# A change to a kernel

A Trainium2 kernel in Tile for eight cores. Each change is traced through the code before it is run; then its result is given, and at the end why.

## The inputs

From the reference program:

~~~python
kernel_name = 'mk_adj_resnorm_d2_adj_r2_2b12ed'
_drawn_inputs = setup_float32
def setup_float32(seed: int=0):
    np.random.seed(seed)
    _w = jnp.asarray
    def _rec_inputs():
        import jax
        import jax.numpy as jnp
        _gk = jax.random.key(0)
        x = -0.000929 + 1 * jax.random.normal(jax.random.fold_in(_gk, 1), (2048, 128), jnp.float32)
        _w = (1.0 + jnp.arange(2048, dtype=jnp.float32)) ** (-0.5)
        _w = _w / _w.mean()
        _pij = jnp.clip(0.000976562 * _w[:, None] * _w[None, :], 0.0, 1.0)
        _a = jax.random.uniform(jax.random.fold_in(_gk, 2), (2048, 2048)) < _pij
        _a = jnp.logical_or(_a, jnp.eye(2048, dtype=bool))
        _af = _a.astype(jnp.float32)
        _af = _af * jax.random.uniform(jax.random.fold_in(_gk, 3), (2048, 2048), jnp.float32, 0.05, 1)
        adj = _af
        return (x, adj)
    x, adj = _rec_inputs()
    def _L0_gnn_setup():
        import jax, jax.numpy as jnp
        import numpy as np
        N = 4096
        D = 128
        key = jax.random.key(0)
        kx, ka, kw1, kw2 = jax.random.split(key, 4)
        x = jax.random.normal(kx, (N, D), dtype=jnp.float32)
        A = jax.random.uniform(ka, (N, N), dtype=jnp.float32)
        s = 0.05
        W1 = jax.random.normal(kw1, (D, D), dtype=jnp.float32) * s
        b1 = jnp.zeros((D,), dtype=jnp.float32)
        W2 = jax.random.normal(kw2, (D, D), dtype=jnp.float32) * s
        b2 = jnp.zeros((D,), dtype=jnp.float32)
        return {'x': x, 'A': A, 'W1': W1, 'b1': b1, 'W2': W2, 'b2': b2}
    _L0_gnn_all = _L0_gnn_setup()
    _L0_gnn_in = {k: v for k, v in _L0_gnn_all.items() if k in ('W1', 'b1', 'W2', 'b2')}
    del _L0_gnn_all
    def _L1_gnn_setup():
        import jax, jax.numpy as jnp
        import numpy as np
        N = 4096
        F_IN = 128
        FILTERS = 128
        EDGE_PROB = 0.004
        key = jax.random.key(0)
        k_x, k_a, k_w1, k_w2, k_w3 = jax.random.split(key, 5)
        x = jax.random.normal(k_x, (N, F_IN), dtype=jnp.float32)
        A = (jax.random.uniform(k_a, (N, N)) < EDGE_PROB).astype(jnp.float32)
        scale = 1.0 / np.sqrt(F_IN)
        W1 = jax.random.normal(k_w1, (F_IN, FILTERS), dtype=jnp.float32) * scale
        W2 = jax.random.normal(k_w2, (F_IN, FILTERS), dtype=jnp.float32) * scale
        W3 = jax.random.normal(k_w3, (F_IN, FILTERS), dtype=jnp.float32) * scale
        return {'x': x, 'A': A, 'W1': W1, 'W2': W2, 'W3': W3}
    _L1_gnn_all = _L1_gnn_setup()
    _L1_gnn_in = {k: v for k, v in _L1_gnn_all.items() if k in ('W1', 'W2', 'W3')}
    del _L1_gnn_all
    return {'x': x, 'adj': adj, 'L0_gnn_W1': _L0_gnn_in['W1'], 'L0_gnn_b1': _L0_gnn_in['b1'], 'L0_gnn_W2': _L0_gnn_in['W2'], 'L0_gnn_b2': _L0_gnn_in['b2'], 'L1_gnn_W1': _L1_gnn_in['W1'], 'L1_gnn_W2': _L1_gnn_in['W2'], 'L1_gnn_W3': _L1_gnn_in['W3']}
def setup_float32(seed=0):
    import zlib
    import numpy as np
    out = dict(_drawn_inputs(seed))
    spreads = {'L0_gnn_b1': (0.0, 0.1), 'L0_gnn_b2': (0.0, 0.1)}
    factors = {}
    for name, (base, spread) in spreads.items():
        noise = np.random.default_rng([zlib.crc32(name.encode()), seed]).standard_normal(out[name].shape)
        drawn = base * np.exp(spread * noise) if base else spread * noise
        out[name] = jnp.asarray(drawn.astype(out[name].dtype))
    for name, factor in factors.items():
        out[name] = (out[name] * factor).astype(out[name].dtype)
    return out
def setup_inputs():
    return {k: jnp.asarray(v).astype(jnp.bfloat16) for k, v in setup_float32(0).items()}
~~~

## The kernel

This version passes the check below.

~~~python
import concourse.bass as bass
from concourse import mybir
from concourse.masks import make_identity
BF = mybir.dt.bfloat16
F32 = mybir.dt.float32
ACT = mybir.ActivationFunctionType
ALU = mybir.AluOpType
ENG = mybir.EngineType
GROUPS = [list(range(8))]
P = 128
F = 128
H = 64
def input_shard_spec():
    return {}
def kernel(tc, ins, outs):
    nc = tc.nc
    x, adj, out = ins["x"], ins["adj"], outs[0]
    a_src = adj[:, :].rearrange("(t p r) j -> t p r j", t=2, r=8)
    x_src = x[:, :].rearrange("(t p r) f -> t p r f", t=2, r=8)
    o_dst = out[:, :].rearrange("(t p r) f -> t p r f", t=2, r=8)
    with (
        tc.sbuf_pool(name="const", bufs=1) as cp,
        tc.sbuf_pool(name="work", bufs=1) as wp,
        tc.psum_pool(name="ptr", bufs=2) as ptr,
        tc.psum_pool(name="pmm", bufs=1) as pmm,
    ):
        every = {}
        mine = {}
        for t in range(2):
            for n in ("h", "o"):
                every[n, t] = wp.tile([P, 8, F], BF, name=f"ev_{n}{t}")
                mine[n, t] = wp.tile([P, F], BF, name=f"mi_{n}{t}")
            for n in ("u", "t", "v"):
                for h in range(2):
                    every[n, t, h] = wp.tile([P, 8, H], BF, name=f"ev_{n}{t}{h}")
                    if n == "u":
                        continue
                    mine[n, t, h] = wp.tile([P, H], BF, name=f"mi_{n}{t}{h}")
        with (
            tc.collective(replica_groups=GROUPS, shared_outs=[e[:] for e in every.values()], sems=len(every)) as cc,
            tc.manual_schedule(engines={ENG.PE, ENG.DVE, ENG.Activation, ENG.SP, ENG.Pool}),
        ):
            sem = dict(zip(every, cc.sems))
            junk = cp.tile([P, 512], BF, name="junk")
            nc.vector.memset(junk[:], 0.0)
            ones = cp.tile([1, P], BF, name="ones")
            nc.vector.memset(ones[:], 1.0)
            bank_no = [0]
            def bank(i, name, cols=F):
                bank_no[0] += 1
                return pmm.tile([P, cols], F32, name=f"{name}_{bank_no[0]}", tag=f"bank{i}")
            def warm(n, cols=128, i=5):
                jps = bank(i, "jps", cols)
                for _ in range(n):
                    nc.tensor.matmul(jps[:], junk[:, :P], junk[:, :cols], start=True, stop=True)
            xs = [cp.tile([P, 8, F], BF, name=f"xs{c}") for c in range(2)]
            anat = {(t, c): cp.tile([P, 1024], BF, name=f"anat{t}{c}") for t in range(2) for c in range(2)}
            w = {n: cp.tile([F, F], BF, name=n) for n in ins if "_W" in n}
            b = {n: cp.tile([1, F], BF, name=n) for n in ins if "_b" in n}
            xown = cp.tile([P, 2, F], BF, name="xown")
            nc.scalar.dma_start(out=xs[0][:], in_=x_src[0])
            pid = nc.sync.partition_id()
            def load_a(t, c, lo=0, hi=P):
                src = a_src[t, lo:hi, bass.ds(pid, 1), c * 1024:(c + 1) * 1024].squeeze(1)
                nc.sync.dma_start(out=anat[t, c][lo:hi, :], in_=src)
            load_a(0, 0)
            nc.sync.dma_start(out=xs[1][:], in_=x_src[1])
            load_a(0, 1)
            load_a(1, 0)
            load_a(1, 1, 0, 64)
            load_a(1, 1, 64, 128)
            for i in range(1, 3):
                nc.sync.dma_start(out=w[f"L0_gnn_W{i}"][:], in_=ins[f"L0_gnn_W{i}"][:, :])
                nc.sync.dma_start(out=b[f"L0_gnn_b{i}"][:], in_=ins[f"L0_gnn_b{i}"][:].unsqueeze(0))
            b2col = cp.tile([P, 1], BF, name="b2col")
            nc.sync.dma_start(out=b2col[:], in_=ins["L0_gnn_b2"][:].unsqueeze(1))
            for i in range(1, 4):
                nc.sync.dma_start(out=w[f"L1_gnn_W{i}"][:], in_=ins[f"L1_gnn_W{i}"][:, :])
            for t in range(2):
                nc.sync.dma_start(out=xown[:, t, :], in_=x_src[t, :, bass.ds(pid, 1), :].squeeze(1))
            epst = {}
            for e in (1e-5, 9e-5):
                epst[e] = cp.tile([P, 1], F32, name=f"eps{len(epst)}")
                nc.vector.memset(epst[e][:], e)
            jact = cp.tile([P, 1], F32, name="jact")
            nc.scalar.activation(jact[:], epst[1e-5][:], ACT.Sqrt)
            ident = cp.tile([P, P], BF, name="ident")
            make_identity(nc, ident[:])
            cmat = cp.tile([P, P], BF, name="cmat")
            nc.vector.tensor_scalar_add(cmat[:], ident[:], -1.0 / F)
            ident3 = cp.tile([P, P], BF, name="ident3")
            nc.vector.tensor_scalar_mul(ident3[:], ident[:], 3.0)
            warm(7, 512)
            at = {(t, c): cp.tile([P, 8, P], BF, name=f"at{t}{c}") for t in range(2) for c in range(2)}
            turn = [0]
            def transposes(t, c, lo=0, hi=P):
                for h in range(2):
                    i = turn[0] % 4
                    turn[0] += 1
                    pool, tag = (ptr, "pt") if i % 2 == 0 else (pmm, f"bank{4 + i // 2}")
                    pt = pool.tile([P, 4, hi - lo], BF, name=f"pt{turn[0]}", tag=tag)
                    for k in range(4):
                        blk = anat[t, c][lo:hi, :].rearrange("p (j r) -> p r j", r=8)[:, h * 4 + k, :]
                        nc.tensor.transpose(pt[:, k, :], blk, ident[lo:hi, lo:hi])
                    dst = at[t, c][:, 4 * h:4 * h + 4, lo:hi]
                    if h == 0:
                        nc.vector.tensor_copy(dst, pt[:])
                    else:
                        nc.scalar.copy(dst, pt[:])
            acc = {}
            wps = {}
            def part(v, t, c, lo=0, hi=P, stop=True, after=None):
                for r in range(8):
                    if after is not None and r == 4:
                        after()
                    last = c == 1 and r == 7 and stop
                    nc.tensor.matmul(acc[t][:, lo:hi], v[:, r, :], at[t, c][:, r, lo:hi], start=c == 0 and r == 0, stop=last)
            def to_sb(t, name):
                s = wp.tile([P, P], BF, name=f"{name}{t}")
                if t == 0:
                    nc.vector.tensor_copy(s[:], acc[t][:])
                else:
                    nc.scalar.copy(s[:], acc[t][:])
                return s
            def bias_mm(t, layer):
                wps[t] = bank(2 + t, "wps")
                nc.tensor.matmul(wps[t][:], ones[:], b[f"L0_gnn_b{layer}"][:], start=True, stop=False)
            def w_mm(t, layer, s):
                nc.tensor.matmul(wps[t][:], s[:], w[f"L0_gnn_W{layer}"][:], start=False, stop=True)
            def send(*key, src=None):
                src = mine[key][:] if src is None else src
                inc = cc.remote_dma_broadcast_einops(every[key][:], src, remote_sem=sem[key], repeat="R p f -> S p R f")
                cc.wait_inc(sem[key], inc, acquire=[every[key][:]])
            class LN:
                def __init__(self, n, t, src, eps):
                    self.src, self.eps = src, eps
                    self.st = wp.tile([P, 6], F32, name=f"st{n}{t}")
                    self.mv = wp.tile([P, 2], F32, name=f"mv{n}{t}")
                    self.rs = wp.tile([P, 1], F32, name=f"rs{n}{t}")
                def stats(self):
                    nc.vector.bn_stats(self.st[:], self.src)
                def aggr(self):
                    nc.vector.bn_aggr(self.mv[:], self.st[:])
                    nc.scalar.activation(self.rs[:], self.mv[:, 1:2], ACT.Sqrt, bias=epst[self.eps][:])
                def recip(self):
                    nc.vector.reciprocal(self.rs[:], self.rs[:])
                def apply(self, dst):
                    nc.vector.tensor_scalar(dst, self.src, self.mv[:, 0:1], self.rs[:], op0=ALU.subtract, op1=ALU.mult)
            for t in range(2):
                acc[t] = bank(t, "acc")
            transposes(0, 0)
            transposes(0, 1)
            part(xs[0], 0, 0)
            transposes(1, 0)
            part(xs[1], 0, 1)
            ax0 = to_sb(0, "ax")
            transposes(1, 1, 0, 64)
            part(xs[0], 1, 0)
            transposes(1, 1, 64, 128)
            bias_mm(0, 1)
            w_mm(0, 1, ax0)
            nc.vector.tensor_scalar_max(mine["h", 0][:], wps[0][:], 0.0)
            send("h", 0)
            part(xs[1], 1, 1, 0, 64, stop=False)
            bias_mm(1, 1)
            part(xs[1], 1, 1, 64, 128)
            ax1 = to_sb(1, "ax")
            warm(2)
            w_mm(1, 1, ax1)
            nc.vector.tensor_scalar_max(mine["h", 1][:], wps[1][:], 0.0)
            send("h", 1)
            bias_mm(0, 2)
            w3p = bank(4, "w3p")
            nc.tensor.matmul(w3p[:], cmat[:], w["L1_gnn_W3"][:], start=True, stop=True)
            w3c = cp.tile([P, F], BF, name="w3c")
            nc.scalar.copy(w3c[:], w3p[:])
            b2f = cp.tile([P, 1], F32, name="b2f")
            nc.scalar.copy(b2f[:], b2col[:])
            def flip(src, name):
                pt = ptr.tile([P, 2, P], BF, name="ptf", tag="pt")
                s = wp.tile([P, 2, P], BF, name=name)
                for t in range(2):
                    nc.tensor.transpose(pt[:, t, :], src(t), ident[:])
                nc.scalar.copy(s[:], pt[:])
                return s
            xT = flip(lambda t: xown[:, t, :], "xT")
            for t in range(2):
                acc[t] = bank(t, "acc")
            part(every["h", 0], 0, 0)
            part(every["h", 0], 1, 0)
            bias_mm(1, 2)
            part(every["h", 1], 0, 1)
            ah0 = to_sb(0, "ah")
            part(every["h", 1], 1, 1, after=lambda: w_mm(0, 2, ah0))
            ah1 = to_sb(1, "ah")
            z = {t: wp.tile([P, F], F32, name=f"z{t}") for t in range(2)}
            y = {t: wp.tile([P, F], BF, name=f"y{t}") for t in range(2)}
            rT = {t: wp.tile([P, P], BF, name=f"rT{t}") for t in range(2)}
            wt = {t: bank(t, "wt") for t in range(2)}
            up = {}
            for t, ah in ((0, ah0), (1, ah1)):
                if t == 1:
                    w_mm(t, 2, ah)
                nc.tensor.matmul(wt[t][:], w["L0_gnn_W2"][:], ah[:], start=True, stop=True)
            ln = {t: LN("y", t, z[t][:], 1e-5) for t in range(2)}
            def res(t):
                nc.vector.scalar_tensor_tensor(z[t][:], wps[t][:], 0.0, xown[:, t, :], op0=ALU.max, op1=ALU.add)
                nc.scalar.activation(rT[t][:], wt[t][:], ACT.Relu, bias=b2f[:])
                up[t] = bank(4 + t, "up")
                nc.tensor.matmul(up[t][:], xT[:, t, :], w3c[:], start=True, stop=False)
                nc.tensor.matmul(up[t][:], rT[t][:], w3c[:], start=False, stop=True)
            mu = {t: wp.tile([P, F], BF, name=f"mu{t}") for t in range(2)}
            def u_out(t):
                nc.vector.tensor_scalar_mul(mu[t][:], up[t][:], ln[t].rs[:])
                for h in range(2):
                    send("u", t, h, src=mu[t][:, h * H:(h + 1) * H])
            res(0)
            ln[0].stats()
            res(1)
            ln[0].aggr()
            ln[1].stats()
            ln[0].recip()
            ln[1].aggr()
            u_out(0)
            ln[1].recip()
            u_out(1)
            for t in range(2):
                ln[t].apply(y[t][:])
            warm(20, i=2)
            yT = flip(lambda t: y[t][:], "yT")
            def rows(out_ap, src, t, c, h, stop):
                for r in range(8):
                    nc.tensor.matmul(out_ap, at[t, c][:, r, :], every[src, c, h][:, r, :], start=False, stop=stop and r == 7)
            def step(src, dst, wn):
                for h in range(2):
                    ps = {t: bank(2 * h + t, "st", H) for t in range(2)}
                    for t in range(2):
                        nc.tensor.matmul(ps[t][:], yT[:, t, :], w[wn][:, h * H:(h + 1) * H], start=True, stop=False)
                    for c in range(2):
                        for t in range(2):
                            rows(ps[t][:], src, t, c, h, c == 1)
                    nc.vector.tensor_copy(mine[dst, 0, h][:], ps[0][:])
                    send(dst, 0, h)
                    nc.scalar.copy(mine[dst, 1, h][:], ps[1][:])
                    send(dst, 1, h)
            step("u", "t", "L1_gnn_W2")
            step("t", "v", "L1_gnn_W1")
            zp = {t: bank(4 + t, "zp") for t in range(2)}
            for t in range(2):
                nc.tensor.matmul(zp[t][:], ident3[:], y[t][:], start=True, stop=False)
            for h in range(2):
                for c in range(2):
                    for t in range(2):
                        rows(zp[t][:, h * H:(h + 1) * H], "v", t, c, h, c == 1 and h == 1)
            ln = {t: LN("o", t, zp[t][:], 9e-5) for t in range(2)}
            ln[0].stats()
            ln[0].aggr()
            ln[1].stats()
            ln[0].recip()
            ln[1].aggr()
            ln[0].apply(mine["o", 0][:])
            send("o", 0)
            ln[1].recip()
            ln[1].apply(mine["o", 1][:])
            send("o", 1)
            for t in range(2):
                nc.sync.dma_start(out=o_dst[t], in_=every["o", t][:])
~~~

## The check

Each version is built for the chip and then run in the instruction-level simulator with its race detector on. The run must end, and the outputs must be finite and agree with the reference within bounds. A version can fail by a data race, a semaphore race, a deadlock, NaN or inf, wrong values, a read of memory that it has not written, or a refusal by the build. The simulator fills memory that was never written with NaN and refuses most reads of bytes that still belong to an earlier tile. Tile gives a tile its slot at its first write; tiles of one tag take their slots in the order in which the code first writes them, while other ready work may be reordered; a deadlock over slots is found when the kernel is built.

## Change 1, to the kernel above

~~~diff
--- before.py
+++ after.py
@@ -43,8 +43,9 @@
             sem = dict(zip(every, cc.sems))
             junk = cp.tile([P, 512], BF, name="junk")
             nc.vector.memset(junk[:], 0.0)
-            ones = cp.tile([1, P], BF, name="ones")
-            nc.vector.memset(ones[:], 1.0)
+            e0 = cp.tile([P, P], BF, name="e0")
+            nc.vector.memset(e0[:], 0.0)
+            nc.vector.memset(e0[0:1, :], 1.0)
             bank_no = [0]
             def bank(i, name, cols=F):
                 bank_no[0] += 1
@@ -56,7 +57,9 @@
             xs = [cp.tile([P, 8, F], BF, name=f"xs{c}") for c in range(2)]
             anat = {(t, c): cp.tile([P, 1024], BF, name=f"anat{t}{c}") for t in range(2) for c in range(2)}
             w = {n: cp.tile([F, F], BF, name=n) for n in ins if "_W" in n}
-            b = {n: cp.tile([1, F], BF, name=n) for n in ins if "_b" in n}
+            b = {n: cp.tile([P, F], BF, name=n) for n in ins if "_b" in n}
+            for n in b:
+                nc.vector.memset(b[n][:], 0.0)
             xown = cp.tile([P, 2, F], BF, name="xown")
             nc.scalar.dma_start(out=xs[0][:], in_=x_src[0])
             pid = nc.sync.partition_id()
@@ -64,26 +67,29 @@
                 src = a_src[t, lo:hi, bass.ds(pid, 1), c * 1024:(c + 1) * 1024].squeeze(1)
                 nc.sync.dma_start(out=anat[t, c][lo:hi, :], in_=src)
             load_a(0, 0)
+            load_a(0, 1)
             nc.sync.dma_start(out=xs[1][:], in_=x_src[1])
-            load_a(0, 1)
             load_a(1, 0)
-            load_a(1, 1, 0, 64)
-            load_a(1, 1, 64, 128)
-            for i in range(1, 3):
-                nc.sync.dma_start(out=w[f"L0_gnn_W{i}"][:], in_=ins[f"L0_gnn_W{i}"][:, :])
-                nc.sync.dma_start(out=b[f"L0_gnn_b{i}"][:], in_=ins[f"L0_gnn_b{i}"][:].unsqueeze(0))
+            load_a(1, 1)
+            def load_w(n):
+                nc.sync.dma_start(out=w[n][:], in_=ins[n][:, :])
+            def load_b(n):
+                nc.sync.dma_start(out=b[n][0:1, :], in_=ins[n][:].unsqueeze(0))
+            load_w("L0_gnn_W1")
+            load_b("L0_gnn_b1")
+            load_w("L1_gnn_W3")
+            x_own = x[:, :].rearrange("(t p r) f -> p t r f", t=2, r=8)[:, :, bass.ds(pid, 1), :].squeeze(2)
+            nc.sync.dma_start(out=xown[:], in_=x_own)
+            load_w("L0_gnn_W2")
+            load_b("L0_gnn_b2")
             b2col = cp.tile([P, 1], BF, name="b2col")
             nc.sync.dma_start(out=b2col[:], in_=ins["L0_gnn_b2"][:].unsqueeze(1))
-            for i in range(1, 4):
-                nc.sync.dma_start(out=w[f"L1_gnn_W{i}"][:], in_=ins[f"L1_gnn_W{i}"][:, :])
-            for t in range(2):
-                nc.sync.dma_start(out=xown[:, t, :], in_=x_src[t, :, bass.ds(pid, 1), :].squeeze(1))
-            epst = {}
-            for e in (1e-5, 9e-5):
-                epst[e] = cp.tile([P, 1], F32, name=f"eps{len(epst)}")
-                nc.vector.memset(epst[e][:], e)
+            load_w("L1_gnn_W2")
+            load_w("L1_gnn_W1")
+            nhalf = cp.tile([P, 1], F32, name="nhalf")
+            nc.vector.memset(nhalf[:], -0.5)
             jact = cp.tile([P, 1], F32, name="jact")
-            nc.scalar.activation(jact[:], epst[1e-5][:], ACT.Sqrt)
+            nc.scalar.activation(jact[:], nhalf[:], ACT.Relu)
             ident = cp.tile([P, P], BF, name="ident")
             make_identity(nc, ident[:])
             cmat = cp.tile([P, P], BF, name="cmat")
@@ -93,28 +99,27 @@
             warm(7, 512)
             at = {(t, c): cp.tile([P, 8, P], BF, name=f"at{t}{c}") for t in range(2) for c in range(2)}
             turn = [0]
-            def transposes(t, c, lo=0, hi=P):
-                for h in range(2):
+            def transposes(t, c, cuts=((0, 4), (4, 8))):
+                for n, (lo, hi) in enumerate(cuts):
                     i = turn[0] % 4
                     turn[0] += 1
                     pool, tag = (ptr, "pt") if i % 2 == 0 else (pmm, f"bank{4 + i // 2}")
-                    pt = pool.tile([P, 4, hi - lo], BF, name=f"pt{turn[0]}", tag=tag)
-                    for k in range(4):
-                        blk = anat[t, c][lo:hi, :].rearrange("p (j r) -> p r j", r=8)[:, h * 4 + k, :]
-                        nc.tensor.transpose(pt[:, k, :], blk, ident[lo:hi, lo:hi])
-                    dst = at[t, c][:, 4 * h:4 * h + 4, lo:hi]
-                    if h == 0:
+                    pt = pool.tile([P, hi - lo, P], BF, name=f"pt{turn[0]}", tag=tag)
+                    for r in range(lo, hi):
+                        blk = anat[t, c][:].rearrange("p (j r) -> p r j", r=8)[:, r, :]
+                        nc.tensor.transpose(pt[:, r - lo, :], blk, ident[:])
+                    dst = at[t, c][:, lo:hi, :]
+                    if n % 2 == 0:
                         nc.vector.tensor_copy(dst, pt[:])
                     else:
                         nc.scalar.copy(dst, pt[:])
             acc = {}
             wps = {}
-            def part(v, t, c, lo=0, hi=P, stop=True, after=None):
+            def part(v, t, c, after=None):
                 for r in range(8):
-                    if after is not None and r == 4:
+                    if after is not None and r == 5:
                         after()
-                    last = c == 1 and r == 7 and stop
-                    nc.tensor.matmul(acc[t][:, lo:hi], v[:, r, :], at[t, c][:, r, lo:hi], start=c == 0 and r == 0, stop=last)
+                    nc.tensor.matmul(acc[t][:], v[:, r, :], at[t, c][:, r, :], start=c == 0 and r == 0, stop=c == 1 and r == 7)
             def to_sb(t, name):
                 s = wp.tile([P, P], BF, name=f"{name}{t}")
                 if t == 0:
@@ -124,7 +129,7 @@
                 return s
             def bias_mm(t, layer):
                 wps[t] = bank(2 + t, "wps")
-                nc.tensor.matmul(wps[t][:], ones[:], b[f"L0_gnn_b{layer}"][:], start=True, stop=False)
+                nc.tensor.matmul(wps[t][:], e0[:], b[f"L0_gnn_b{layer}"][:], start=True, stop=False)
             def w_mm(t, layer, s):
                 nc.tensor.matmul(wps[t][:], s[:], w[f"L0_gnn_W{layer}"][:], start=False, stop=True)
             def send(*key, src=None):
@@ -141,9 +146,7 @@
                     nc.vector.bn_stats(self.st[:], self.src)
                 def aggr(self):
                     nc.vector.bn_aggr(self.mv[:], self.st[:])
-                    nc.scalar.activation(self.rs[:], self.mv[:, 1:2], ACT.Sqrt, bias=epst[self.eps][:])
-                def recip(self):
-                    nc.vector.reciprocal(self.rs[:], self.rs[:])
+                    nc.gpsimd.scalar_tensor_tensor(self.rs[:], self.mv[:, 1:2], self.eps, nhalf[:], op0=ALU.add, op1=ALU.pow)
                 def apply(self, dst):
                     nc.vector.tensor_scalar(dst, self.src, self.mv[:, 0:1], self.rs[:], op0=ALU.subtract, op1=ALU.mult)
             for t in range(2):
@@ -151,19 +154,17 @@
             transposes(0, 0)
             transposes(0, 1)
             part(xs[0], 0, 0)
-            transposes(1, 0)
             part(xs[1], 0, 1)
             ax0 = to_sb(0, "ax")
-            transposes(1, 1, 0, 64)
-            part(xs[0], 1, 0)
-            transposes(1, 1, 64, 128)
+            transposes(1, 0)
             bias_mm(0, 1)
+            bias_mm(1, 1)
             w_mm(0, 1, ax0)
             nc.vector.tensor_scalar_max(mine["h", 0][:], wps[0][:], 0.0)
             send("h", 0)
-            part(xs[1], 1, 1, 0, 64, stop=False)
-            bias_mm(1, 1)
-            part(xs[1], 1, 1, 64, 128)
+            transposes(1, 1, ((0, 3), (3, 5), (5, 8)))
+            part(xs[0], 1, 0)
+            part(xs[1], 1, 1)
             ax1 = to_sb(1, "ax")
             warm(2)
             w_mm(1, 1, ax1)
@@ -216,51 +217,48 @@
                     send("u", t, h, src=mu[t][:, h * H:(h + 1) * H])
             res(0)
             ln[0].stats()
+            ln[0].aggr()
             res(1)
-            ln[0].aggr()
             ln[1].stats()
-            ln[0].recip()
+            u_out(0)
             ln[1].aggr()
-            u_out(0)
-            ln[1].recip()
             u_out(1)
             for t in range(2):
                 ln[t].apply(y[t][:])
             warm(20, i=2)
+            zp = {t: bank(4 + t, "zp") for t in range(2)}
+            for t in range(2):
+                nc.tensor.matmul(zp[t][:], ident3[:], y[t][:], start=True, stop=False)
             yT = flip(lambda t: y[t][:], "yT")
-            def rows(out_ap, src, t, c, h, stop):
+            def rows(out_ap, src, t, c, h, start, stop):
                 for r in range(8):
-                    nc.tensor.matmul(out_ap, at[t, c][:, r, :], every[src, c, h][:, r, :], start=False, stop=stop and r == 7)
+                    nc.tensor.matmul(out_ap, at[t, c][:, r, :], every[src, c, h][:, r, :], start=start and r == 0, stop=stop and r == 7)
             def step(src, dst, wn):
                 for h in range(2):
                     ps = {t: bank(2 * h + t, "st", H) for t in range(2)}
                     for t in range(2):
-                        nc.tensor.matmul(ps[t][:], yT[:, t, :], w[wn][:, h * H:(h + 1) * H], start=True, stop=False)
-                    for c in range(2):
-                        for t in range(2):
-                            rows(ps[t][:], src, t, c, h, c == 1)
+                        rows(ps[t][:], src, t, 0, h, True, False)
+                    for t in range(2):
+                        nc.tensor.matmul(ps[t][:], yT[:, t, :], w[wn][:, h * H:(h + 1) * H], start=False, stop=False)
+                    for t in range(2):
+                        rows(ps[t][:], src, t, 1, h, False, True)
                     nc.vector.tensor_copy(mine[dst, 0, h][:], ps[0][:])
                     send(dst, 0, h)
                     nc.scalar.copy(mine[dst, 1, h][:], ps[1][:])
                     send(dst, 1, h)
             step("u", "t", "L1_gnn_W2")
             step("t", "v", "L1_gnn_W1")
-            zp = {t: bank(4 + t, "zp") for t in range(2)}
-            for t in range(2):
-                nc.tensor.matmul(zp[t][:], ident3[:], y[t][:], start=True, stop=False)
             for h in range(2):
                 for c in range(2):
                     for t in range(2):
-                        rows(zp[t][:, h * H:(h + 1) * H], "v", t, c, h, c == 1 and h == 1)
+                        rows(zp[t][:, h * H:(h + 1) * H], "v", t, c, h, False, c == 1 and h == 1)
             ln = {t: LN("o", t, zp[t][:], 9e-5) for t in range(2)}
             ln[0].stats()
             ln[0].aggr()
             ln[1].stats()
-            ln[0].recip()
             ln[1].aggr()
             ln[0].apply(mine["o", 0][:])
             send("o", 0)
-            ln[1].recip()
             ln[1].apply(mine["o", 1][:])
             send("o", 1)
             for t in range(2):
~~~

### Trace

1. The hunks, in order.
 - `ones` [1,128] becomes `e0` [128,128], zeroed, with row 0 set to 1.
 - The bias tiles grow to [128,128], are zeroed, and the DMA fills row 0.
 - Loads are reordered; `load_a(1, 1)` is whole; `xown` comes in one DMA; `epst` gives way to `nhalf`; the warm-up activation is Relu.
 - `transposes` cuts by blocks r; its PSUM tile is [P, hi-lo, P] under tags `pt`, `bank4`, `bank5`.
 - `part` loses its column range; `after` fires at r=5.
 - `bias_mm` uses `e0`; `aggr` computes the inverse root on GpSimd; `recip` goes.
 - The first-layer order changes.
 - The LN order changes; `zp` (bank4, bank5) opens before `yT`; `rows` gets `start`; `step` starts with rows of c=0.

2. Bias product. `nc.tensor.matmul(wps[t][:], e0[:], b[...][:], start=True, stop=False)` gives out[m,f] = sum over k of e0[k,m]·b[k,f]. Only k=0 has e0=1, so the result is b[0,f] for every m. Are rows 1 to 127 of `b` written? `nc.vector.memset(b[n][:], 0.0)` covers them, so no NaN meets a zero. Row 0 is written twice, by the memset and by `load_b`, on two engines. The overlap within one tile is an ordinary write-after-write, for which Tile makes the semaphore. The same holds for the two memsets of `e0`. Each DVE memset precedes its DMA in the text, so the later value stays.

3. Loads. `load_w` is called for L0 W1, L1 W3, L0 W2, L1 W2 and L1 W1: all five entries of `w`. `load_b` is called for b1 and b2, and `b2col` stays. `load_a` covers (0,0), (0,1), (1,0), (1,1); both `xs` are loaded. For `xown`, the view "(t p r) f -> p t r f" with r cut to `pid` and squeezed at dim 2 is [128,2,128], and element [p,t,f] is x row t·1024+p·8+pid. The former `x_src[t, :, pid, :]` names the same row. The SBUF side has partitions in dim 0. This closes.

4. Transposes. Call turns run 0 to 8: (0,0) uses 0,1; (0,1) uses 2,3; (1,0) uses 4,5; (1,1) uses 6,7,8. Turns 0,2,4,6,8 take `pt` (two slots); turns 1 and 5 take bank4; turns 3 and 7 take bank5. The largest tile is 4·128·2 = 1024 B per partition, inside one 2 KiB bank. The cuts (0,3), (3,5), (5,8) cover r=0..7 once. `pt[:, r - lo, :]` has index 0 to 2 at most, and `dst = at[t, c][:, lo:hi, :]` matches its shape. The Trainium skill says a PE transpose of 2-byte elements writes in pairs; each block has unit step and 128 elements starting on a 256 B boundary, so each element lands properly. `ident` is now full size, matching full 128-partition inputs.

5. Could the slots deadlock? Turn 8 needs turn 4's slot, released by a DVE copy. DVE order is: copies of turns 0 and 2, `ax0`, copy of turn 4, max of h0, copies of turns 6 and 8. PE order is: (0,0), (0,1), both parts of t=0, (1,0), both bias matmuls, `w_mm(0, 1)`, (1,1). The max waits for `w_mm(0, 1)`, which waits for `ax0`; that waits for parts already issued. No arrow points from an earlier PE item to a DVE item that needs a later PE item. ScalarE copies turns 1, 3, 5, 7 and then `ax1`, in step with PE. `warm(2)` in bank5 waits for the turn-7 copy, which needs only issued transposes. `w3p` in bank4 follows turn 5. Closed.

6. `part` and the biases. `acc[1]` now has a single group: start at c=0, r=0, stop at c=1, r=7, whole tile. The two `wps` are banks 2 and 3, so opening both biases together lets neither clear the other's bits. `after` at r=5 places `w_mm(0, 2, ah0)` in bank 2 inside a group in bank 1; a clear by `first_mm` reaches only its own bank, and `w_mm` has start=False anyway.

7. The GpSimd instruction: `nc.gpsimd.scalar_tensor_tensor(self.rs[:], self.mv[:, 1:2], self.eps, nhalf[:], op0=ALU.add, op1=ALU.pow)`. The argument order matches the DVE use in `res` (out, in0, scalar, in1), so the value is (var+eps)^(-0.5). `rs`, `mv[:, 1:2]` and `nhalf` are all SBUF fp32 [128,1]; the PSUM ban for GpSimd is not touched, since the zp statistics are read by `bn_stats` on DVE. `nhalf` is memset over all partitions before use. Variance is nonnegative and eps positive, so the base is positive. Whether the builder takes `pow` on this engine is not stated by the Trainium skill; no printed line argues against it. `Pool` is in the engine set of `manual_schedule`.

8. Who orders `rs`? Pool writes, DVE reads as a pointer scalar in `u_out` and `apply`: a tracked dependency across engines. `mv` from `bn_aggr` to Pool is likewise. Every `.recip()` call is gone, four in all, and no `epst` or `ones` remains. Without `recip`, `rs` is already inverse, and `u_out` and `apply` multiply by it once.

9. If the sends run through Pool, does the pow queue behind a wait? Pool's program order would be pow0, sends u,0,0 and u,0,1, pow1, sends u,1. Even if each `wait_inc` blocked Pool, each peer's u,0 sends depend only on its own pow0 and mu0, not on pow1. For the output, pow0 and pow1 precede both o sends. All cores run the same order, so no cycle forms. Each key has its own semaphore, unchanged.

10. `zp` early. Bank4 and bank5 last held `up[0]` and `up[1]`, read by DVE in `u_out`; zp's first matmul needs y, written by later DVE applies, and it waits for the tile release. After it, which tiles use bank4 or bank5? `flip` uses `ptr`, `step` uses banks 2h+t = 0 to 3, `warm(20, i=2)` came earlier in bank2. None does. So 3·y and the set bits stay through both steps, and the final rows, all start=False, accumulate on disjoint column halves opened by one 128-column start.

11. `step`. For h=0: rows c=0 starts ps[0] in bank0 and ps[1] in bank1 at r=0; the yT·W matmul adds with start=False over the same 64 columns; rows c=1 stops at r=7. Same sum in another order. For h=1, banks 2 and 3. In the second `step`, bank0's tile waits for the first's DVE copy. Operands `every[src, c, h]` follow the `acquire` of the sends. For t to v, sends of half h=0 go before half h=1 rows, as the loop needs only src halves from the preceding step.

12. LN order. DVE: z0, stats0, aggr0, z1, stats1, mu0, aggr1, mu1, applies. mu0 needs `up[0]` from PE and rs0 from Pool; `up[0]` needs `rT[0]` from ScalarE, issued in `res(0)`. `up[1]` does not need mu0, having its own bank5. No cycle.

13. Weighing. No fault was found. The riskiest new access is the GpSimd inverse root, whose operands are all SBUF and written first, with `nhalf` filled by `nc.vector.memset(nhalf[:], -0.5)`; its remaining uncertainty is acceptance by the build. Next is the long-held zp accumulation, closed by `bank(2 * h + t, "st", H)`, which keeps the steps off banks 4 and 5. The forecast is a pass.

Verdict before the run: it passes the check (chance of passing: 85 in 100).

### Result

The version was refused by the build.

~~~text
ValueError: I-386: Engine Pool is invalid for TensorScalarPtr instruction. Must be DVE. A scalar_tensor_tensor runs only on the Vector engine (DVE), and the compiler refuses the program. Use nc.vector.scalar_tensor_tensor
~~~

## Trying a fix

The message refuses a `scalar_tensor_tensor` on Pool; it calls the instruction TensorScalarPtr and admits only DVE. The one such call is in `LN.aggr`, where change 1 replaced the Sqrt activation and `recip` by `nc.gpsimd.scalar_tensor_tensor(..., op0=ALU.add, op1=ALU.pow)`. All four `aggr` calls, two for "y" and two for "o", build it. The other `scalar_tensor_tensor`, in `res`, is already on `nc.vector`. A repair has to supply (var + eps)^(-0.5) in instructions that their engines take. Splitting the fused form does that: DVE adds `self.eps` into `rs`, then a two-tensor Pool instruction raises `rs` to `nhalf`. This keeps the power on Pool as the change intended, restores no Sqrt or reciprocal, and rests nothing on whether DVE takes `pow`.

~~~diff
--- before.py
+++ after.py
@@ -147,5 +147,6 @@
                 def aggr(self):
                     nc.vector.bn_aggr(self.mv[:], self.st[:])
-                    nc.gpsimd.scalar_tensor_tensor(self.rs[:], self.mv[:, 1:2], self.eps, nhalf[:], op0=ALU.add, op1=ALU.pow)
+                    nc.vector.tensor_scalar_add(self.rs[:], self.mv[:, 1:2], self.eps)
+                    nc.gpsimd.tensor_tensor(self.rs[:], self.rs[:], nhalf[:], op=ALU.pow)
                 def apply(self, dst):
                     nc.vector.tensor_scalar(dst, self.src, self.mv[:, 0:1], self.rs[:], op0=ALU.subtract, op1=ALU.mult)
~~~

No `scalar_tensor_tensor` remains on Pool. The new Pool operands are all fp32 [128,1] in SBUF, and `rs` is written by DVE before Pool reads it, which Tile orders; the later DVE uses wait for Pool. No tile or bank is added. The remaining risk is that the build refuses `pow` in a two-tensor Pool instruction, or that this refusal hid another fault in the large change. A pass is more likely than not. Chance of passing: 76 in 100.

The patched version passed the check.

The run confirms that Pool takes `tensor_tensor` with `pow` on these operands and that the rest of change 1 passes; the patched version was not run on a chip. The patch cures the fault: the refused instruction is gone and the power stays on Pool. It gives up the fused form, adding one DVE instruction to each of the four `aggr` calls. The message names `nc.vector.scalar_tensor_tensor` as another mend; no run tried `pow` there.

## Why change 1 failed

The rule comes from the message: a `scalar_tensor_tensor` runs only on the Vector engine. Before the change, `aggr` kept to that rule because its root was a ScalarE `Sqrt` with the epsilon as bias, followed by the Vector reciprocal in `recip`.

On a chip. The build refuses this version, so no program exists and nothing reaches a chip.

The trace in hindsight. Step 7 went wrong. It quoted the failing line and checked argument order, SBUF placement and the sign of the base. Of what the builder takes on Pool it asked only about `pow`, and closed that with "no printed line argues against it", which rests on the absence of a rule. Its match with the call in `res` showed only the argument order: that call is `nc.vector.scalar_tensor_tensor`, so it was no evidence for Pool. The refusal concerns the opcode on that engine; the patched version keeps `pow` on Pool.

Before the run, the printed code showed a new pairing of opcode and engine, used nowhere in the earlier kernel. Step 13 named this instruction as riskiest and build acceptance as its uncertainty, yet still forecast a pass.

Step 9 supposed that `wait_inc` might block Pool. As called in `send`, without `block_collective=True`, it executes nothing and delays later accesses to the acquired buffer, so its conclusion stands on a simpler ground. Recounting the nine transpose turns and the four removed `recip` calls confirms those counts in steps 4 and 8.

To carry over. When a change moves arithmetic to GpSimd, check that the opcode itself may run on Pool, separately from operand memories and the ALU operation. `scalar_tensor_tensor` may not, while the patched version's `tensor_tensor` with `pow` may.
